# A change to a kernel

A Trainium2 kernel in Tile. Each change is traced through the code before it is run; then its result is given, and at the end why.

## The inputs

The reference program's inputs, by name, type and shape:

~~~text
x: float32 [4, 1024, 1024]
fside_BxSxS_0: float32 [4, 1024, 1024]
cond_512: float32 [4, 256]
L0_cond_w: float32 [1024]
L0_cond_u: float32 [1024]
L0_ffn_weight: float32 [1024, 1024]
L0_ffn_bias: float32 [1024]
~~~

## The kernel

This version passes the check below.

~~~python
from contextlib import ExitStack
import math
import concourse.bass as bass
import concourse.tile as tile
from concourse import mybir
from concourse.masks import make_identity
from concourse._compat import with_exitstack
F32 = mybir.dt.float32
F32R = mybir.dt.float32r
AF = mybir.ActivationFunctionType
ALU = mybir.AluOpType
AX = mybir.AxisListType
E30 = math.exp(30.0)
G_MIN = 2.0**-40
F32_MAX = 3.4028234663852886e38
@with_exitstack
def kernel_body(
    ctx: ExitStack,
    tc: tile.TileContext,
    x: bass.AP,
    kv: bass.AP,
    time_emb: bass.AP,
    w: bass.AP,
    u: bass.AP,
    weight: bass.AP,
    bias: bass.AP,
    out: bass.AP,
):
    nc = tc.nc
    P = 128
    B, T, C = x.shape
    TD = time_emb.shape[1]
    NT = T // P
    NC = C // P
    H = 512
    NH = T // H
    PER = H // P
    const = ctx.enter_context(tc.tile_pool(name="const", bufs=1))
    gpool = ctx.enter_context(tc.tile_pool(name="gpool", bufs=3 * NC))
    rows = ctx.enter_context(tc.tile_pool(name="rows", bufs=2))
    gate_rows = ctx.enter_context(tc.tile_pool(name="gate_rows", bufs=3))
    resid = ctx.enter_context(tc.tile_pool(name="resid", bufs=2))
    work = ctx.enter_context(tc.tile_pool(name="work", bufs=2))
    eu_pool = ctx.enter_context(tc.tile_pool(name="eu_pool", bufs=3))
    own = ctx.enter_context(tc.tile_pool(name="own", bufs=2))
    den_pool = ctx.enter_context(tc.tile_pool(name="den_pool", bufs=3))
    num_pool = ctx.enter_context(tc.tile_pool(name="num_pool", bufs=3))
    ps_c = ctx.enter_context(tc.tile_pool(name="ps_c", bufs=1, space=bass.MemoryType.PSUM))
    ps_k = ctx.enter_context(tc.tile_pool(name="ps_k", bufs=1, space=bass.MemoryType.PSUM))
    ps_g = ctx.enter_context(tc.tile_pool(name="ps_g", bufs=1, space=bass.MemoryType.PSUM))
    ps_o = ctx.enter_context(tc.tile_pool(name="ps_o", bufs=3, space=bass.MemoryType.PSUM))
    k_rows = {}
    sg_rows = {}
    x_res = {}
    x_pairs = {}
    k_ps = {}
    sg_ps = {}
    dens = {}
    nums = {}
    eus = {}
    euks = {}
    gated = {}
    inits = {}
    prods = {}
    z_sb = {}
    turned = {}
    w_rows = {}
    def log_exp_tables():
        nc.scalar.preload_act_table_set("natural_log_exp_and_others")
    def column_block(t, g):
        b, cc = divmod(g, NC)
        return t[b, :, cc * P : (cc + 1) * P].rearrange("(n p) c -> p n c", p=P)
    def load_k(g):
        t = rows.tile([P, NT, P], F32, tag="k_rows", name=f"k_rows_{g}")
        nc.sync.dma_start(out=t, in_=column_block(kv, g))
        k_rows[g] = t
    def load_gate(g):
        t = gate_rows.tile([P, NT, P], F32, tag="sg_rows", name=f"sg_rows_{g}")
        nc.sync.dma_start(out=t, in_=column_block(x, g))
        sg_rows[g] = t
    def act_gate(g):
        nc.scalar.activation(sg_rows[g], sg_rows[g], AF.Sigmoid)
    def group(q):
        b, r = divmod(q, NH * NC)
        h, oc = divmod(r, NC)
        return b, h, oc
    def pair_of(t, q):
        b, h, oc = group(q)
        return t[b, h * H : (h + 1) * H, oc * P : (oc + 2) * P].rearrange(
            "(n p) c -> p n c", p=P
        )
    def hold(q, t):
        x_pairs[q] = t
        x_res[q], x_res[q + 1] = t[:, :, :P], t[:, :, P:]
    def stage(q):
        t = resid.tile([P, PER, 2 * P], F32, tag="x_res", name=f"staged_{q}")
        hold(q, t)
    def store(q):
        nc.sync.dma_start(out=pair_of(out, q), in_=x_pairs[q])
    def add_x(b, n):
        rows = slice(2 * n * P, 2 * (n + 1) * P)
        nc.gpsimd.dma_start(
            out=out[b, rows, :], in_=x[b, rows, :], accum_op=ALU.add, max_dma_last_dim=8192
        )
    def column(tag, *shape):
        return const.tile([P, *shape], F32, tag=tag, name=tag)
    ident = column("ident", P)
    make_identity(nc, ident)
    setup = own.tile([P, T], F32, tag="euk", name="setup")
    ub_rows = setup[: 2 * NC, :P]
    w_channels = setup[:NC, H : H + P]
    ones = setup[:B, P : 2 * P]
    emb = setup[:B, 2 * P : 2 * P + TD]
    tf_col = const.tile([B, 1], F32, tag="tf_col", name="tf_col")
    tf_diag = const.tile([B, B], F32, tag="tf_diag", name="tf_diag")
    wub = column("wub", 3, NC)
    bias_col = wub[:, 2, :]
    half = column("half", B)
    neg_s = column("neg_s", B)
    ew = column("ew", NC)
    dec0 = column("dec0", NC)
    decay = column("decay", B, NC)
    gain = column("gain", B, NC)
    inv_g = column("inv_g", B, NC)
    ln_g = column("ln_g", B, NC)
    u_g = column("u_g", B, NC)
    top = column("top", B, NC)
    floor = column("floor", B, NC)
    bank = ps_c.tile([P, H], F32, tag="bank", name="bank")
    decay_ps = bank[:, : B * NC].rearrange("p (b n) -> p b n", n=NC)
    edge = column("edge", B, NC)
    def scalars_of_batches():
        nc.vector.memset(ones, 1.0)
        nc.vector.tensor_reduce(tf_col, emb, AX.X, ALU.add)
        nc.scalar.activation(tf_col, tf_col, AF.Exp, scale=-1.0)
        nc.vector.tensor_scalar(tf_col, tf_col, 1.0, F32_MAX, ALU.add, ALU.min)
        nc.vector.reciprocal(tf_col, tf_col)
        nc.vector.tensor_scalar(tf_diag, ident[:B, :B], tf_col, None, ALU.mult)
    def spread_tf():
        tf = ps_o.tile([P, B], F32, tag="po", name="tf")
        nc.tensor.matmul(tf, ones, tf_diag, start=True, stop=True)
        return tf
    def decay_of_channels(wub_ps):
        nc.tensor.transpose(wub_ps[:, :NC], w_channels, ident[:NC, :NC])
        nc.vector.tensor_copy(wub[:, 0, :], wub_ps[:, :NC])
        nc.scalar.activation(ew, wub[:, 0, :], AF.Exp)
        nc.scalar.activation(dec0, ew, AF.Exp, scale=-1.0)
    def others_of_channels(wub_ps):
        ub = wub_ps[:, NC : 3 * NC]
        nc.tensor.transpose(ub, ub_rows, ident[: 2 * NC, : 2 * NC])
        nc.scalar.copy(wub[:, 1:, :], ub.rearrange("p (i n) -> p i n", n=NC))
    def over_batches(t):
        return t.unsqueeze(1).to_broadcast([P, B, NC])
    def scalars_of_both(tf):
        nc.vector.tensor_scalar(half, tf, 0.5, 0.5, ALU.mult, ALU.add)
        nc.vector.tensor_mul(
            decay, over_batches(dec0), half.unsqueeze(2).to_broadcast([P, B, NC])
        )
        nc.vector.tensor_copy(decay_ps, decay)
        nc.gpsimd.tensor_scalar(gain, decay, -1.0, 1.0, ALU.mult, ALU.add)
        nc.gpsimd.tensor_scalar(edge, decay, 1.0, None, ALU.add)
        nc.gpsimd.tensor_mul(gain, gain, edge)
        nc.gpsimd.tensor_scalar(gain, gain, G_MIN, None, ALU.max)
    def scalars_of_own_terms():
        nc.scalar.activation(ln_g, gain, AF.Ln)
        nc.gpsimd.tensor_sub(u_g, over_batches(wub[:, 1, :]), ln_g)
        nc.vector.reciprocal(inv_g, gain)
        nc.gpsimd.tensor_scalar(top, inv_g, E30, None, ALU.mult)
        nc.gpsimd.tensor_mul(edge, decay, inv_g)
        nc.gpsimd.tensor_scalar(floor, inv_g, 1e-8, None, ALU.mult)
    def scalars_needed_late(tf):
        nc.vector.tensor_scalar(neg_s, tf, -0.2, -0.8, ALU.mult, ALU.add)
        nc.gpsimd.tensor_scalar(neg_s, neg_s, 1.0 / C, None, ALU.mult)
    wT = const.tile([P, NC, C], F32R, tag="wT", name="wT")
    alpha = const.tile([P, NC], F32, tag="alpha", name="alpha")
    out_scale = column("out_scale", B, NC)
    shift = const.tile([P, 1], F32, tag="shift", name="shift")
    def load_weight(oc):
        wr = resid.tile([P, C], F32, tag="x_res", name=f"w_rows_{oc}")
        nc.sync.dma_start(out=wr, in_=weight[oc * P : (oc + 1) * P, :])
        w_rows[oc] = wr
    def prepare_weight(oc):
        wr = w_rows[oc]
        for h in range(NC // PER):
            tr = ps_o.tile([P, PER, P], F32, tag="po", name=f"wtr_{oc}_{h}")
            for j in range(PER):
                ic = h * PER + j
                nc.tensor.transpose(tr[:, j, :], wr[:, ic * P : (ic + 1) * P], ident)
            nc.scalar.activation(
                wT[:, h * PER : (h + 1) * PER, oc * P : (oc + 1) * P],
                tr,
                AF.Sign,
                scale=2.0**100,
                bias=shift,
            )
        nc.scalar.activation(wr, wr, AF.Abs, accum_out=alpha[:, oc : oc + 1])
    def out_scales():
        for b in range(B):
            nc.scalar.activation(
                out_scale[:, b, :], alpha, AF.Copy, scale=neg_s[:, b : b + 1]
            )
    def pe_transpose_k(g):
        kT = ps_k.tile([P, T], F32, tag="kT", name=f"kT_{g}")
        for s in range(NT):
            nc.tensor.transpose(kT[:, s * P : (s + 1) * P], k_rows[g][:, s, :], ident)
        k_ps[g] = kT
    def pe_transpose_gate(g):
        t = ps_g.tile([P, T], F32, tag="sgT", name=f"sgT_{g}")
        for s in range(NT):
            nc.tensor.transpose(t[:, s * P : (s + 1) * P], sg_rows[g][:, s, :], ident)
        sg_ps[g] = t
    def act_exponentials(g):
        b, cc = divmod(g, NC)
        den = den_pool.tile([P, T], F32, tag="den", name=f"den_{g}")
        nc.scalar.activation(den, k_ps[g], AF.Exp)
        dens[g] = den
    def act_own_exponentials(g):
        b, cc = divmod(g, NC)
        eu = eu_pool.tile([P, T], F32, tag="eu", name=f"eu_{g}")
        nc.scalar.activation(eu, k_ps[g], AF.Exp, bias=u_g[:, b, cc : cc + 1])
        eus[g] = eu
    halves = [slice(h * H, (h + 1) * H) for h in range(NH)]
    first_parts = [slice(0, H // 2), slice(H // 2, H), slice(H, T)]
    first_rows = []
    first_ps = []
    def load_first_k():
        for i, ts in enumerate(first_parts):
            t = rows.tile([P, NT, P], F32, tag="k_rows", name="k_rows_0") if i == 0 else (
                eu_pool.tile([P, NT, P], F32, tag="eu", name=f"k_rows_0_{i}")
            )
            blocks = slice(ts.start // P, ts.stop // P)
            nc.sync.dma_start(out=t[:, blocks, :], in_=column_block(kv, 0)[:, blocks, :])
            first_rows.append(t)
            if i == 0:
                nc.sync.dma_start(out=emb, in_=time_emb)
    def pe_transpose_first_k(i):
        ts = first_parts[i]
        pool, tag = (ps_k, "kT") if i == 2 else (ps_o, "po")
        t = pool.tile([P, ts.stop - ts.start], F32, tag=tag, name=f"kT_0_{i}")
        for j in range(ts.start // P, ts.stop // P):
            at = j * P - ts.start
            nc.tensor.transpose(t[:, at : at + P], first_rows[i][:, j, :], ident)
        first_ps.append(t)
    def act_first_exponentials(i):
        if i == 0:
            dens[0] = den_pool.tile([P, T], F32, tag="den", name="den_0")
        nc.scalar.activation(dens[0][:, first_parts[i]], first_ps[i], AF.Exp)
    def first_numerator(i):
        ts = first_parts[i]
        if i == 0:
            nums[0] = num_pool.tile([P, T], F32, tag="num", name="num_0")
        num = nums[0]
        nc.vector.scalar_tensor_tensor(
            num[:, ts], dens[0][:, ts], E30, first_ps[i], ALU.min, ALU.mult
        )
        nc.vector.tensor_tensor_scan(
            num[:, ts],
            decay_ps[:, 0, :1].to_broadcast([P, ts.stop - ts.start]),
            num[:, ts],
            num[:, ts.start - 1 : ts.start] if i else 0.0,
            ALU.mult,
            ALU.add,
        )
    def first_own_terms():
        eu = eu_pool.tile([P, T], F32, tag="eu", name="eu_0")
        euk = own.tile([P, T], F32, tag="euk", name="euk_0")
        eus[0], euks[0] = eu, euk
        for i, ts in enumerate(first_parts):
            nc.scalar.activation(eu[:, ts], first_ps[i], AF.Exp, bias=u_g[:, 0, :1])
            nc.vector.scalar_tensor_tensor(
                euk[:, ts], eu[:, ts], top[:, 0, :1], first_ps[i], ALU.min, ALU.mult
            )
    def pool_clamp(g):
        nc.gpsimd.tensor_scalar(dens[g], dens[g], E30, 0.0, ALU.min, ALU.max)
    def dve_numerator_terms(g):
        num = num_pool.tile([P, T], F32, tag="num", name=f"num_{g}")
        nc.vector.scalar_tensor_tensor(num, dens[g], E30, k_ps[g], ALU.min, ALU.mult)
        nums[g] = num
    def dve_own_terms(g):
        b, cc = divmod(g, NC)
        euk = own.tile([P, T], F32, tag="euk", name=f"euk_{g}")
        nc.vector.scalar_tensor_tensor(
            euk, eus[g], top[:, b, cc : cc + 1], k_ps[g], ALU.min, ALU.mult
        )
        euks[g] = euk
    def decay_row(g):
        b, cc = divmod(g, NC)
        return decay_ps[:, b, cc : cc + 1].to_broadcast([P, T])
    def forward(g, t):
        nc.vector.tensor_tensor_scan(t, decay_row(g), t, 0.0, ALU.mult, ALU.add)
    def act_edge(g, t, which):
        b, cc = divmod(g, NC)
        init = work.tile([P, 1], F32, tag=which, name=f"{which}_{g}")
        nc.scalar.activation(
            init, t[:, T - 1 :], AF.Copy, scale=edge[:, b, cc : cc + 1]
        )
        inits[g, which] = init
    def backward(g, t, which):
        back = t[:, ::-1]
        nc.vector.tensor_tensor_scan(
            back, decay_row(g), back, inits[g, which], ALU.mult, ALU.add
        )
    def dma_own_numerator(g):
        nc.gpsimd.dma_start(out=nums[g], in_=euks[g], accum_op=ALU.add)
    def dve_denominator(g, ts=slice(0, T)):
        b, cc = divmod(g, NC)
        nc.vector.scalar_tensor_tensor(
            dens[g][:, ts], eus[g][:, ts], top[:, b, cc : cc + 1], dens[g][:, ts],
            ALU.min, ALU.add,
        )
    def floor_den(g, ts=slice(0, T), engine=nc.gpsimd):
        b, cc = divmod(g, NC)
        engine.tensor_scalar(
            dens[g][:, ts], dens[g][:, ts], F32_MAX, floor[:, b, cc : cc + 1],
            ALU.min, ALU.max,
        )
    def act_log(g, ts=slice(0, T)):
        b, cc = divmod(g, NC)
        nc.scalar.activation(
            eus[g][:, ts], dens[g][:, ts], AF.Ln, scale=gain[:, b, cc : cc + 1]
        )
    def act_reciprocal(g, ts=slice(0, T)):
        b, cc = divmod(g, NC)
        rec = eus[g][:, ts]
        nc.scalar.activation(
            rec, rec, AF.Exp, scale=-1.0, bias=ln_g[:, b, cc : cc + 1]
        )
    def den_product(g, ts=slice(0, T), engine=nc.gpsimd):
        engine.tensor_mul(dens[g][:, ts], dens[g][:, ts], eus[g][:, ts])
    def num_product(g, ts=slice(0, T), engine=nc.gpsimd):
        engine.tensor_mul(nums[g][:, ts], nums[g][:, ts], eus[g][:, ts])
    def dve_newton_gate(g, ts=slice(0, T)):
        den = dens[g][:, ts]
        nc.vector.scalar_tensor_tensor(
            den, den, -2.0, sg_ps[g][:, ts], ALU.add, ALU.mult
        )
    def gated_product(g, ts=slice(0, T), engine=nc.gpsimd):
        engine.tensor_mul(nums[g][:, ts], dens[g][:, ts], nums[g][:, ts])
    def act_hi(g, h):
        t = gpool.tile([P, 2, H], F32R, tag="gated", name=f"gated_{g}_{h}")
        nc.scalar.copy(t[:, 0, :], nums[g][:, h * H : (h + 1) * H])
        gated[divmod(g, NC) + (h,)] = t
    def lo_part(g, h, engine=nc.gpsimd):
        t = gated[divmod(g, NC) + (h,)]
        engine.tensor_sub(
            t[:, 1, :], nums[g][:, h * H : (h + 1) * H], t[:, 0, :].bitcast(F32)
        )
    def pe_product(q, blocks):
        b, h, oc = group(q)
        if q not in prods:
            prods[q] = ps_o.tile([P, H], F32, tag="po", name=f"po_{q}")
        for cc in blocks:
            for i in range(2):
                nc.tensor.matmul(
                    prods[q],
                    wT[:, cc, oc * P : (oc + 1) * P],
                    gated[b, cc, h][:, i, :],
                    start=(cc == 0 and i == 0),
                    stop=(cc == NC - 1 and i == 1),
                )
    def act_scale(q):
        b, h, oc = group(q)
        one = slice(oc, oc + 1)
        z = work.tile([P, H], F32, tag="z", name=f"z_{q}")
        nc.scalar.activation(
            z, prods[q], AF.Identity, scale=out_scale[:, b, one], bias=bias_col[:, one]
        )
        z_sb[q] = z
    def pe_turn(q):
        t = ps_o.tile([P, PER, P], F32, tag="po", name=f"turned_{q}")
        for s in range(PER):
            nc.tensor.transpose(t[:, s, :], z_sb[q][:, s * P : (s + 1) * P], ident)
        turned[q] = t
    wide = {}
    x_rows = {}
    last = B - 1
    def load_x_rows(n, pool, tag):
        t = pool.tile([P, C], F32, tag=tag, name=f"x_rows_{n}")
        nc.sync.dma_start(out=t, in_=x[last, n * P : (n + 1) * P, :])
        x_rows[n] = t
    alpha_of_rows = const.tile([NC, P], F32, tag="alpha_of_rows", name="alpha_of_rows")
    alpha_dram = nc.dram_tensor("alpha_of_last", (C,), F32, kind="Internal").ap()
    def store_alpha():
        t = ps_o.tile([NC, P], F32, tag="po", name="alpha_turned")
        nc.tensor.transpose(t, out_scale[:, last, :], ident)
        nc.scalar.copy(alpha_of_rows, t)
        nc.sync.dma_start(
            out=alpha_dram.rearrange("(n p) -> n p", p=P), in_=alpha_of_rows
        )
    def load_along_rows(pool, tag, name, values):
        t = pool.tile([P, C], F32, tag=tag, name=name)
        nc.sync.dma_start(out=t, in_=values.unsqueeze(0).to_broadcast([P, C]))
        return t
    def open_wide(n, part):
        if n == 2:
            wide[2, 0] = ps_o.tile([P, H], F32, tag="po", name="wide_t")
            wide[2, 1] = bank
        elif n in (0, 3, 5):
            pool, tag = (ps_g, "sgT") if n == 3 else (ps_k, "kT")
            t = pool.tile([P, 2, H], F32, tag=tag, name=f"wide_{n}")
            wide[n, 0], wide[n, 1] = t[:, 0, :], t[:, 1, :]
        else:
            t = ps_o.tile([P, H], F32, tag="po", name=f"wide_{n}_{part}")
            wide[n, part] = t
    def pe_wide_columns(t, n, cols, blocks):
        h, s = divmod(n, PER)
        for cc in blocks:
            for i in range(2):
                nc.tensor.matmul(
                    t,
                    gated[last, cc, h][:, i, s * P : (s + 1) * P],
                    wT[:, cc, cols],
                    start=(cc == 0 and i == 0),
                    stop=(cc == NC - 1 and i == 1),
                )
    def pe_wide_product(n, part, blocks):
        if (n, part) not in wide:
            open_wide(n, part)
        pe_wide_columns(wide[n, part], n, columns(part), blocks)
    def dve_add_bias(n):
        nc.vector.tensor_add(x_rows[n], x_rows[n], bias_rows)
    def columns(part):
        return slice(part * H, (part + 1) * H)
    def leave_columns(ps, n, cols):
        width = cols.stop - cols.start
        t = work.tile([P, width], F32, tag="z", name=f"wide_{n}_{cols.start}")
        nc.vector.tensor_mul(t, ps, alpha_rows[:, cols])
        xs = x_rows[n][:, cols]
        nc.vector.tensor_add(xs, xs, t)
    def leave_wide(n, part):
        leave_columns(wide[n, part], n, columns(part))
    def store_wide(n, part):
        rows = out[last, n * P : (n + 1) * P, columns(part)]
        nc.sync.dma_start(out=rows, in_=x_rows[n][:, columns(part)])
    def finish_wide(n):
        dve_add_bias(n)
        nc.sync.dma_start(out=out[last, n * P : (n + 1) * P, :], in_=x_rows[n])
    def act_leave(q):
        if q % 2 == 0:
            stage(q)
        nc.scalar.copy(x_res[q], turned[q])
        if q % 2 == 1:
            store(q - 1)
    steps = B * NC
    lag = NC + 1
    front, back = range(NC // 2), range(NC // 2, NC)
    parts = {g: [[] for _ in range(5)] for g in range(steps)}
    late = {g: [] for g in range(steps)}
    groups = NH * NC
    def pieces(qs):
        return [(q, part) for q in qs for part in (front, back)]
    def fill(g, part, items):
        for i, piece in enumerate(items):
            ahead, at = divmod(part + i, 5)
            parts[g + ahead][at].append(piece)
    for g in range(lag, 2 * NC + 1):
        for part, piece in enumerate(pieces((2 * (g - lag), 2 * (g - lag) + 1))):
            parts[g][part].append(piece)
    q, g = groups, 2 * NC
    fill(g, 4, pieces(range(q, 2 * q)))
    parts[g + 1][0] = [(q, range(NC // 2, NC - 1))]
    parts[g + 1][1].insert(0, (q, range(NC - 1, NC)))
    q, g = 2 * groups, 3 * NC
    for i in range(3):
        parts[g - 1][2 + i].append((q + i, front))
        parts[g][1 + i].append((q + i, range(NC // 2, NC - 1)))
        late[g + 1].append((q + i, range(NC - 1, NC)))
    for part, piece in enumerate(pieces((q + 3, q + 4))):
        parts[g + 1][1 + part].append(piece)
    fill(g + 2, 0, pieces(range(q + 5, q + groups)))
    adds = {g: [] for g in range(steps + 1)}
    for b in range(B - 1):
        for n in range(NT // 2):
            adds[min((b + 2) * NC + 2 * n, steps)].append((b, n))
    with tc.manual_schedule():
        nc.scalar.dma_start(out=w_channels, in_=w.rearrange("(n c) -> n c", c=P))
        log_exp_tables()
        load_first_k()
        for i, v in enumerate((u, bias)):
            nc.gpsimd.dma_start(
                out=ub_rows[i * NC : (i + 1) * NC, :],
                in_=v.rearrange("(n c) -> n c", c=P),
            )
        load_k(1)
        load_gate(0)
        load_gate(1)
        nc.vector.memset(shift, 2.0**-60)
        wub_ps = ps_g.tile([P, T], F32, tag="sgT", name="wub_ps")
        scalars_of_batches()
        decay_of_channels(wub_ps)
        pe_transpose_first_k(0)
        tf = spread_tf()
        act_first_exponentials(0)
        scalars_of_both(tf)
        pe_transpose_first_k(1)
        act_first_exponentials(1)
        pe_transpose_first_k(2)
        act_first_exponentials(2)
        others_of_channels(wub_ps)
        first_numerator(0)
        first_numerator(1)
        scalars_of_own_terms()
        first_numerator(2)
        first_own_terms()
        scalars_needed_late(tf)
        fresh, ready, scaled, leaving = [], [], [], []
        def product(pieces):
            for q, blocks in pieces:
                pe_product(q, blocks)
                if blocks[-1] == NC - 1:
                    fresh.append(q)
        def done():
            while fresh:
                ready.append(fresh.pop(0))
        def scale():
            while ready:
                scaled.append(ready.pop(0))
                act_scale(scaled[-1])
        def turn():
            if scaled:
                leaving.append(scaled.pop(0))
                pe_turn(leaving[-1])
        def leave():
            if leaving:
                act_leave(leaving.pop(0))
        for g in range(steps):
            b, cc = divmod(g, NC)
            final = g == steps - 1
            if g + 2 < steps:
                load_k(g + 2)
                load_gate(g + 2)
            else:
                load_x_rows(g + 2 - steps, rows, "k_rows")
                load_x_rows(g + 4 - steps, gate_rows, "sg_rows")
            if g < NC:
                load_weight(g)
            if final:
                alpha_rows = load_along_rows(den_pool, "den", "alpha_rows", alpha_dram)
            if g > 0:
                dve_denominator(g - 1)
                dma_own_numerator(g - 1)
            for i in adds[g]:
                add_x(*i)
            if final:
                done()
            scale()
            done()
            if g > 1:
                act_hi(g - 2, 0)
                act_hi(g - 2, 1)
            product(parts[g][0])
            if final:
                pe_wide_product(2, 0, range(NC - 3))
            turn()
            if g > 0:
                floor_den(g - 1)
            if g > 0 and not adds[g]:
                act_log(g - 1)
            pool_clamp(g)
            if g > 1:
                lo_part(g - 2, 0)
                lo_part(g - 2, 1)
            product(late[g][:2])
            if late[g]:
                done()
            if g > 0:
                forward(g, nums[g])
            act_edge(g, nums[g], "edge_num")
            if g > 0 and adds[g]:
                act_log(g - 1)
            if g > 0:
                act_reciprocal(g - 1)
                den_product(g - 1)
            if g > 0:
                dve_own_terms(g)
            scale()
            done()
            leave()
            if 1 <= g <= NC:
                prepare_weight(g - 1)
            if g == NC:
                out_scales()
            if not final:
                pe_transpose_k(g + 1)
                product(late[g][2:])
                act_exponentials(g + 1)
                act_own_exponentials(g + 1)
            scale()
            product(parts[g][1])
            turn()
            if final:
                for i in ((1, 0), (1, 1), (2, 0)):
                    pe_wide_product(*i, range(NC - 3, NC - 2))
                pe_wide_product(0, 0, range(NC - 2))
            backward(g, nums[g], "edge_num")
            if final:
                dma_own_numerator(g)
            if g > 0:
                num_product(g - 1)
            forward(g, dens[g])
            act_edge(g, dens[g], "edge_den")
            leave()
            done()
            scale()
            if final:
                pe_wide_product(0, 1, range(NC - 2))
            product(parts[g][2])
            if g == steps - 2:
                pe_wide_product(1, 0, range(NC - 3))
            if g > 0:
                dve_newton_gate(g - 1)
            if g > 0 and not final:
                gated_product(g - 1)
            gates = (g + 1, g + 2) if cc % 2 == 1 and not final else ()
            if g == 0:
                gates = (0, 1)
            for i in gates:
                act_gate(i)
            if gates:
                log_exp_tables()
            pe_transpose_gate(g)
            product(parts[g][3])
            turn()
            if parts[g][4]:
                done()
            product(parts[g][4])
            if g == steps - 2:
                pe_wide_product(1, 1, range(NC - 3))
            if final:
                gate = num_pool.tile([P, T], F32, tag="num", name="gate_of_last")
                nc.scalar.copy(gate, sg_ps[g])
                sg_ps[g] = gate
            leave()
            backward(g, dens[g], "edge_den")
            if not final:
                dve_numerator_terms(g + 1)
            if g == NC:
                store_alpha()
        g = steps - 1
        bias_rows = load_along_rows(own, "euk", "bias_rows", bias)
        load_x_rows(4, gate_rows, "sg_rows")
        for i in adds[steps]:
            add_x(*i)
        for i in ((2, 1), (3, 0), (3, 1)):
            pe_wide_product(*i, range(NC - 2))
        for ts in halves:
            dve_denominator(g, ts)
        for ts in halves:
            floor_den(g, ts, nc.vector)
            act_log(g, ts)
        for ts in halves:
            act_reciprocal(g, ts)
        gated_product(g - 1, engine=nc.vector)
        for h in range(NH):
            act_hi(g - 1, h)
        for h, ts in enumerate(halves):
            den_product(g, ts, nc.vector)
            num_product(g, ts, nc.vector)
            dve_newton_gate(g, ts)
            gated_product(g, ts, nc.vector)
            act_hi(g, h)
            lo_part(g - 1, h, nc.vector)
            lo_part(g, h, nc.vector)
        for n in range(5, NT):
            load_x_rows(n, eu_pool, "eu")
        waiting = [(n, part) for n in range(4) for part in range(2)]
        for i in waiting:
            pe_wide_product(*i, range(NC - 2, NC))
        for i in waiting:
            leave_wide(*i)
        biased = iter((0, 4, 1, 5, 2, 6, 3))
        for n in range(4, NT - 1):
            for part in range(2):
                pe_wide_product(n, part, range(NC))
                if n != 5:
                    leave_wide(n, part)
                    finish_wide(next(biased))
            for part in range(2 if n == 5 else 0):
                leave_wide(n, part)
                finish_wide(next(biased))
        dve_add_bias(NT - 1)
        finish_wide(next(biased))
        n = NT - 1
        for cols, pool, tag in (
            (slice(0, H), ps_o, "po"),
            (slice(H, 3 * H // 2), ps_o, "po"),
            (slice(3 * H // 2, C), ps_k, "kT"),
        ):
            bank_of = pool.tile([P, cols.stop - cols.start], F32, tag=tag, name=f"last_{cols.start}")
            pe_wide_columns(bank_of, n, cols, range(NC))
            leave_columns(bank_of, n, cols)
            nc.sync.dma_start(
                out=out[last, n * P : (n + 1) * P, cols], in_=x_rows[n][:, cols]
            )
_INS = [
    'x', 'fside_BxSxS_0', 'cond_512', 'L0_cond_w', 'L0_cond_u', 'L0_ffn_weight', 'L0_ffn_bias'
]
_OUTS = [((4, 1024, 1024), 'float32')]
def kernel(**inputs):
    import numpy as _np
    import concourse.bacc as _bacc
    import concourse.tile as _tile
    from concourse import mybir as _mybir
    from concourse.bass_utils import run_bass_kernel_spmd as _run
    nc = _bacc.Bacc("TRN2", target_bir_lowering=False, num_devices=1)
    arrays, args = {}, []
    for name in _INS:
        a = _np.ascontiguousarray(inputs[name])
        arrays[f"in_{name}_dram"] = a
        args.append(nc.dram_tensor(f"in_{name}_dram", a.shape, _mybir.dt.from_np(a.dtype), kind="ExternalInput").ap())
    for i, (shape, dtype) in enumerate(_OUTS):
        dt = _mybir.dt.from_np(_np.dtype(dtype))
        args.append(nc.dram_tensor(f"out_{i}_dram", shape, dt, kind="ExternalOutput").ap())
    with _tile.TileContext(nc) as tc:
        kernel_body(tc, *args)
    r = _run(nc, [arrays], core_ids=[0])
    got = tuple(r.results[0][f"out_{i}_dram"] for i in range(len(_OUTS)))
    return got[0]
~~~

## The check

Each version is built for the chip and then run in the instruction-level simulator with its race detector on. The run must end, and the outputs must be finite and agree with the reference within bounds. A version can fail by a data race, a semaphore race, a deadlock, NaN or inf, wrong values, a read of memory that it has not written, or a refusal by the build. The simulator fills memory that was never written with NaN and refuses most reads of bytes that still belong to an earlier tile. Tile gives a tile its slot at its first write; tiles of one tag take their slots in the order in which the code first writes them, while other ready work may be reordered; a deadlock over slots is found when the kernel is built.

## Change 1, to the kernel above

~~~diff
--- before.py
+++ after.py
@@ -462,8 +462,8 @@
     parts[g + 1][1].insert(0, (q, range(NC - 1, NC)))
     q, g = 2 * groups, 3 * NC
     for i in range(3):
-        parts[g - 1][2 + i].append((q + i, front))
-        parts[g][1 + i].append((q + i, range(NC // 2, NC - 1)))
+        parts[g][1 + i].append((q + i, front))
+        (parts[g][2 + i] if i < 2 else parts[g + 1][0]).append((q + i, range(NC // 2, NC - 1)))
         late[g + 1].append((q + i, range(NC - 1, NC)))
     for part, piece in enumerate(pieces((q + 3, q + 4))):
         parts[g + 1][1 + part].append(piece)
@@ -512,8 +512,8 @@
         def done():
             while fresh:
                 ready.append(fresh.pop(0))
-        def scale():
-            while ready:
+        def scale(most=2 * groups):
+            while ready and len(scaled) < most:
                 scaled.append(ready.pop(0))
                 act_scale(scaled[-1])
         def turn():
@@ -560,9 +560,6 @@
             if g > 1:
                 lo_part(g - 2, 0)
                 lo_part(g - 2, 1)
-            product(late[g][:2])
-            if late[g]:
-                done()
             if g > 0:
                 forward(g, nums[g])
             act_edge(g, nums[g], "edge_num")
@@ -582,12 +579,17 @@
                 out_scales()
             if not final:
                 pe_transpose_k(g + 1)
-                product(late[g][2:])
+                product(late[g][:2])
                 act_exponentials(g + 1)
                 act_own_exponentials(g + 1)
-            scale()
-            product(parts[g][1])
-            turn()
+            if late[g]:
+                done()
+                product(late[g][2:])
+                scale(1)
+            else:
+                scale()
+                product(parts[g][1])
+                turn()
             if final:
                 for i in ((1, 0), (1, 1), (2, 0)):
                     pe_wide_product(*i, range(NC - 3, NC - 2))
@@ -599,9 +601,25 @@
                 num_product(g - 1)
             forward(g, dens[g])
             act_edge(g, dens[g], "edge_den")
-            leave()
-            done()
-            scale()
+            gates = (g + 1, g + 2) if cc % 2 == 1 and not final else ()
+            if g == 0:
+                gates = (0, 1)
+            if late[g]:
+                scale()
+                product(parts[g][1])
+                turn()
+            if not late[g]:
+                leave()
+                done()
+                scale()
+            for i in gates:
+                act_gate(i)
+            if gates:
+                log_exp_tables()
+            if late[g]:
+                leave()
+                done()
+                scale()
             if final:
                 pe_wide_product(0, 1, range(NC - 2))
             product(parts[g][2])
@@ -611,13 +629,6 @@
                 dve_newton_gate(g - 1)
             if g > 0 and not final:
                 gated_product(g - 1)
-            gates = (g + 1, g + 2) if cc % 2 == 1 and not final else ()
-            if g == 0:
-                gates = (0, 1)
-            for i in gates:
-                act_gate(i)
-            if gates:
-                log_exp_tables()
             pe_transpose_gate(g)
             product(parts[g][3])
             turn()
~~~

### Trace

1. The hunks, in order.
 - Schedule table: for q = 32, 33, 34 the front pieces leave `parts[23][2..4]` for `parts[24][1..3]`, and the cc 4..6 pieces go to `parts[24][2]`, `parts[24][3]` and `parts[25][0]`. Tag "po", three PSUM banks.
 - `scale(most=2 * groups)`: a cap on `len(scaled)`. Tags "po" and "z".
 - Step body: `product(late[g][:2])` and `done()` are removed from before `forward(g, nums[g])`.
 - After `pe_transpose_k(g + 1)`: `late[g][:2]` is issued, then in late steps `done()`, `late[g][2:]`, `scale(1)`, with `parts[g][1]` skipped there.
 - After `act_edge(..., "edge_den")`: gates move up, and the late step gets `scale()`, `parts[g][1]`, `turn()`, gates, `leave()`, `done()`, `scale()`.
 - Old gate block removed from before `pe_transpose_gate(g)`.

2. Sizes: NC=8, NT=8, PER=4, NH=2, groups=16, steps=32. `q, g = 2 * groups, 3 * NC` gives q=32, g=24. `late` is non-empty only at g=25. PSUM is 1+2+2+3 = 8 banks, unchanged.

3. Are the pieces of each chain still in order? The loop gives `parts[24][1]` = [(32, 0..3)]; `parts[24][2]` = [(32, 4..6), (33, 0..3)]; `parts[24][3]` = [(33, 4..6), (34, 0..3)]; `parts[25][0]` = [(34, 4..6)]; then `late[25]` holds block 7 of all three. `start=(cc == 0 and i == 0)` comes first and `stop` last in each chain. Each block appears once. The chains interleave, but each has its own one-bank tile, and the Trainium skill's PSUM page says a `first_mm` clears only the bank it writes. Sums stay intact.

4. Are the gated tiles written before these reads? b=2 block cc is g'=16+cc; `act_hi` and `lo_part` for it run in step g'+2. Blocks 0..3 date from steps 18..21, blocks 4..6 from steps 22..24. The step-24 `lo_part(22, ...)` is above `product(parts[g][1])`, so cc 6 is complete. `parts[25][0]` uses only cc up to 6. Block 7 is g'=23, made at step 25 by `act_hi(23, h)` and `lo_part(23, h)`, both above the new place of `late[g][:2]`. All written.

5. Does any "po" allocation find three tiles whose last reader comes later? Pieces of q 16..31 run from `parts[16][4]` to `parts[23][0]`. Step 20 opens with ready [22], fresh [23] and ends with ready [25] and 26 open. Step 22 likewise ends with ready [30] and 31 open. Step 23: scale 30, product 31 back, turn 30, leave 30, scale 31, turn 31, leave 31. Nothing is live afterwards.

6. Step 24: 32 opens at part 1, 33 at part 2, 34 at part 3: three live, all slots taken. No turn occurs (`scaled` is empty), and no other "po" tile is opened in step 24; `store_alpha` and `prepare_weight` belong to g at most 8.

7. Step 25: part 0 extends 34. The early `scale`, `turn` and `leave` find nothing. After `pe_transpose_k(26)`, blocks 7 of 32 and 33 close them; `done()` gives ready [32, 33]; block 7 of 34 makes fresh [34]. `scale(1)` scales 32 only: live 33, 34. Later `scale()` scales 33: live 34. `product(parts[25][1])` opens 35: live 34, 35. `turn()` opens turned_32: three live. `leave()` frees it; `done()`, `scale()` frees 34: live 35. Part 2 closes 35, part 3 opens 36, `turn()` opens turned_33: three again. `done()` readies 35, part 4 closes 36, `leave()` frees turned_33. Every opening had at most two others live.

8. Does "z" (bufs=2) overflow with two or three scaled? z_32, z_33 occupy both; `pe_turn(32)` reads z_32 before `act_scale(34)` writes z_34. At the end only z_34 remains. Step 26: z_35 joins z_34; turn 34 precedes z_36; turn 35 precedes z_37; turn 36 leaves z_37. Never a third.

9. Slots of step 26: 35 scaled, 37 opened beside 36, turned_34 is third; 36 scaled, 34 left. 37 closes, turned_35 opens and leaves, 37 scaled; 38 opens and closes, turned_36, then 39 is third; leave 36. Step 27: scale 38, close 39, turn 37, leave 37, scale 39, open 40, turn 38, leave 38, close 40, open 41, turned_39 third, close 41, leave 39. It ends ready [40], fresh [41], scaled []: the same shape as step 21. Steps 28 and 29 repeat the steady pattern, so the final wide tiles meet the queue state set by unchanged lines. The old body also ended step 25 with ready [35], fresh [36], scaled [34], so nothing is displaced downstream.

10. Does delaying three groups hold gated tiles too long? The 24 slots of "gated" are held for b=2 by q=39 (h=0) and q=47 (h=1), both later than 34. b=1 tiles are still released by q=31 in step 23. No growth.

11. Gates earlier: `act_gate(g + 2)` needs `sg_rows[g + 2]`, loaded at the head of step g into the slot of g-1, whose last reader is `pe_transpose_gate(g - 1)` one step before. At g=0 the gates (0, 1) were both loaded in the prologue, and they still precede `pe_transpose_gate(0)`. At g=31 gates is (). Each index is sigmoided once: step 0 does 0 and 1, step 1 does 2 and 3, step 29 does 30 and 31.

12. Activation tables: the ScalarE page warns that a function missing from the active set gives wrong results silently. Gates are followed directly by `log_exp_tables()`; what follows in the step is Copy and Identity work, and the next Ln or Exp comes after that reload. The new positions put no Exp or Ln between a Sigmoid and the reload.

13. Cross-engine loops in step 25: `act_scale(32)` sits on ACT after `act_own_exponentials(26)`, which needs kT_26. kT_26 takes the slot of kT_25, whose last reader `dve_own_terms(25)` is above. PE waits at 35 and turned_32 only on scales written earlier. `dve_newton_gate(24)` still precedes `pe_transpose_gate(25)`, keeping the single sgT slot free in order. Stores stay paired: leave order is still 32, 33, 34, ..., with `stage` at even q, so `x_res` cycles as before.

14. Names and operands: `gates` is assigned before use in every step, `late[31]` exists, `groups` exists when the default is evaluated, and no engine operand is new. The riskiest new access is turned_32 taking the third "po" bank while 34 and 35 are open. The `scale(1)` and `scale()` calls above it have freed 32 and 33, which closes it. No fault was found, so a pass is forecast.

Verdict before the run: it passes the check (chance of passing: 93 in 100).

### Result

The version passed the check.

## Why change 1 passed

A near version deadlocked:

~~~text
DeadlockException: Deadlock detected!
Tile turned_32_2631 (needed by I-2632, InstMatmult from kernel.py::372) is waiting for a slot of tag 'po' of pool 'ps_o' (bufs=3); all of that tag's slots are held by po_33_2485, po_34_2494, po_35_2622.
If the tiles on a line above must be live at the same time, raise bufs= for their tag or give some of them another tag.
  line 715, in kernel: with _tile.TileContext(nc) as tc:
~~~

From that version to this one:

~~~diff
--- before.py
+++ after.py
@@ -463,6 +463,6 @@
     q, g = 2 * groups, 3 * NC
     for i in range(3):
-        parts[g - 1][2 + i].append((q + i, front))
-        parts[g][1 + i].append((q + i, range(NC // 2, NC - 1)))
+        parts[g][1 + i].append((q + i, front))
+        (parts[g][2 + i] if i < 2 else parts[g + 1][0]).append((q + i, range(NC // 2, NC - 1)))
         late[g + 1].append((q + i, range(NC - 1, NC)))
     for part, piece in enumerate(pieces((q + 3, q + 4))):
@@ -580,14 +580,15 @@
             if not final:
                 pe_transpose_k(g + 1)
-                product(late[g])
+                product(late[g][:2])
                 act_exponentials(g + 1)
                 act_own_exponentials(g + 1)
             if late[g]:
                 done()
+                product(late[g][2:])
                 scale(1)
             else:
                 scale()
-            product(parts[g][1])
-            turn()
+                product(parts[g][1])
+                turn()
             if final:
                 for i in ((1, 0), (1, 1), (2, 0)):
@@ -604,11 +605,20 @@
             if g == 0:
                 gates = (0, 1)
+            if late[g]:
+                scale()
+                product(parts[g][1])
+                turn()
+            if not late[g]:
+                leave()
+                done()
+                scale()
             for i in gates:
                 act_gate(i)
             if gates:
                 log_exp_tables()
-            leave()
-            done()
-            scale()
+            if late[g]:
+                leave()
+                done()
+                scale()
             if final:
                 pe_wide_product(0, 1, range(NC - 2))
~~~

The tight place is step 25. `late[25]` closes po_32, po_33 and po_34, and `ps_o` has three slots for tag 'po'. In this version `done()` readies 32 and 33, block 7 of 34 follows, and `scale(1)` reads out 32 alone. The added `scale()` in the `if late[g]:` block then issues `act_scale(33)` before `product(parts[g][1])` opens po_35 and before `turn()` opens turned_32. Live tiles are then po_34, po_35 and turned_32: three of three.

In the near version `product(parts[g][1])` and `turn()` came directly after `scale(1)`. po_35 took the slot of po_32, and turned_32 needed a fourth slot. The message names that state: holders po_33, po_34, po_35, waiter turned_32. The only readers that free po_33 and po_34 are `act_scale(33)` and `act_scale(34)`, and both were written after that `turn()`, behind a `leave()` that itself reads turned_32.

The deciding rule, a slot frees only after its tile's last access (here its last reader), fits the message; `tc.manual_schedule()` keeps ACT's written order, so the scales behind that `leave()` cannot go first. The queue state after step 25 is ready [35], fresh [36], scaled [34], as in the older passing body, so later steps are not pushed over three slots. The pass was in the simulator; on a chip it is not run.

The trace in hindsight. The forecast was right. Step 7 decided it: it counts 33 scaled by the second `scale()`, then po_34, po_35 and turned_32 as the three live tiles, exactly where the near version stopped. Step 8 closes the "z" count of two and step 9 carries the queues through steps 26 and 27; both recount correctly. The pass settles the doubts on slot cycles in steps 7 to 9 and 13, and on the deferred chains in steps 3 and 4. Step 9's "repeat the steady pattern" for steps 28 and 29 was asserted rather than counted; the pass covers it. Step 12's table order rests on the code and the ScalarE page.

To carry over. When matrix-product groups are regrouped around a PSUM tag with few slots under `tc.manual_schedule()`, list the live tiles at each new tile's first write, and check that enough earlier tiles have had their last access written before it, especially where a capped drain such as `scale(1)` leaves finished groups unread.
